# A change to a kernel

A Trainium2 kernel in raw Bass. Each change is traced through the code before it is run; then its result is given, and at the end why.

## The inputs

From the reference program:

~~~python
kernel_name = 'mk_conv_attn_hybrid_d4_conv_nhwc1024_r4_eb88f5'
~~~

The reference program's inputs, by name, type and shape:

~~~text
x: float32 [8, 16, 32, 256]
L0_conv_Wt: float32 [128, 256]
L0_conv_Wp: float32 [128, 256]
L0_conv_Wg: float32 [128, 256]
L0_conv_Ww: float32 [256, 128]
L0_conv_gamma: float32 [256]
L0_conv_beta: float32 [256]
L1_conv_Wt: float32 [128, 256]
L1_conv_Wp: float32 [128, 256]
L1_conv_Wg: float32 [128, 256]
L1_conv_Ww: float32 [256, 128]
L1_conv_gamma: float32 [256]
L1_conv_beta: float32 [256]
L2_attn_W_qkv: float32 [256, 384]
L2_attn_W_o: float32 [256, 256]
L2_ffn_proj_w: float32 [8, 256]
L2_ffn_proj_b: float32 [8]
L2_ffn_expert_bias: float32 [8]
L2_ffn_fc1_w: float32 [8, 512, 256]
L2_ffn_fc1_b: float32 [8, 512]
L2_ffn_fc2_w: float32 [8, 256, 512]
L2_ffn_fc2_b: float32 [8, 256]
L2_ffn_sh1_w: float32 [1024, 256]
L2_ffn_sh1_b: float32 [1024]
L2_ffn_sh2_w: float32 [256, 1024]
L2_ffn_sh2_b: float32 [256]
L3_attn_Wq: float32 [256, 256]
L3_attn_Wk: float32 [64, 256]
L3_attn_Wv: float32 [64, 256]
L3_attn_Wo: float32 [256, 256]
L3_attn_Wkc: float32 [4, 16]
L3_attn_Wg_slc: float32 [16, 256]
L3_attn_Wg_swa: float32 [16, 256]
L3_ffn_w1: float32 [8, 256, 1024]
L3_ffn_b1: float32 [8, 1024]
L3_ffn_w2: float32 [8, 1024, 256]
L3_ffn_b2: float32 [8, 256]
L3_ffn_gate_w: float32 [256, 8]
L3_ffn_gate_b: float32 [8]
L3_ffn_expert_biases: float32 [8]
~~~

## The kernel

This version passes the check below. Parts that the changes do not touch are left out, as marked.

~~~python
from contextlib import ExitStack
import numpy as np
import concourse.bass as bass
from concourse import mybir
F32 = mybir.dt.float32
F32R = mybir.dt.float32r
BF16 = mybir.dt.bfloat16
I32 = mybir.dt.int32
U32 = mybir.dt.uint32
ALU = mybir.AluOpType
ACT = mybir.ActivationFunctionType
AX = mybir.AxisListType
ds = bass.ds
P = 128
B, T, N, C = 8, 16, 32, 256
LAT = C // 2
S = T * N
TOK = B * S
KC = C // P
NT = TOK // P
TB = S // P
NH, NKV, HD = 16, 4, 16
GR = NH // NKV
E = 8
# ... lines 25 to 61 left out
    def __init__(self, engine, semaphore, base=0):
        self.engine, self.semaphore, self.base, self.n = engine, semaphore, base, 0
# ... lines 64 to 69 left out
class Net:
    def __init__(self, nc, ctx, dram):
        self.nc, self.ctx, self.dram = nc, ctx, dram
# ... lines 73 to 82 left out
    def sb(self, name, shape, dt, ctx=None):
        return (ctx or self.ctx).enter_context(self.nc.sbuf_tensor(name, shape, dt))
    def ps(self, name, shape, dt, ctx):
        return ctx.enter_context(self.nc.psum_tensor(name, shape, dt))
# ... lines 87 to 98 left out
        self.net, self.name, self.ctx, self.pairs = net, name, ctx, []
# ... lines 100 to 112 left out
def load_tokens(net, ahead):
    nc = net.nc
    with ExitStack() as ctx:
# ... lines 116 to 123 left out
        with nc.Block() as block:
# ... lines 125 to 138 left out
            def _(pe):
                pe.wait_ge(const_in, 16)
                def turn(b, p, first):
# ... lines 142 to 157 left out
            def _(act):
                with act.Fori(0, B // 2) as i:
                    for p in range(2):
                        act.wait_ge(turned_ready, i * 2 + p + 1)
                        act.activation(net.xT[:, 0, ds((i * 2 + p) * S, S)], turned[:, p, 0, :],
                                       ACT.Copy).then_inc(copied_a, 1)
# ... lines 164 to 200 left out
def conv_block(net, layer, to_tokens, weights, ahead=None):
    nc = net.nc
    n_ = f"L{layer}"
    with ExitStack() as ctx:
# ... lines 205 to 255 left out
        with nc.Block() as block:
# ... lines 257 to 261 left out
            def _(pe):
                weights.wait(pe)
                for j in range(3):
                    for k in range(KC):
                        bank, at = ((ps_s[:, 0, :], 2 * j + k) if 2 * j + k < 4 else (ps_s[:, 1, :], 2 * j + k - 4))
# ... lines 267 to 296 left out
                def score(b, p, first):
                    pe.wait_ge(proj_low, b * 3 + 2)
                    for kb in range(TB):
                        if not (first and kb < 2):
                            pe.wait_ge(masked, b * TB + kb - 1)
                        product(ps_s[:, kb % 2, :], cut(phi[p], every, slice(kb * P, (kb + 1) * P)),
                                cut(theta[p], every, every)).then_inc(scored, 1)
                def weigh(b, p, first):
# ... lines 305 to 334 left out
                if to_tokens:
                    def turn(b, p, first):
# ... lines 337 to 352 left out
            def _(act):
                def fetch(b, p, first):
                    if not first:
                        act.wait_ge(projected, b * 3 - 3)
                    act.activation(xb_parts[p][0][:, :, :], net.xT[:, :, ds(b * S, S)], ACT.Copy).then_inc(xb_ready, 1)
                def copy_projections(b, p, first):
                    for j, (src, dst) in enumerate(((ps_theta, theta), (ps_phi, phi), (ps_g, g))):
# ... lines 360 to 362 left out
                        act.activation(dst[p][0][:], src[:], ACT.Copy).then_inc(proj_copied, 1)
                def copy_st(b, p):
                    act.wait_ge(st_ready, b + 1)
                    act.activation(st[p][0][:, :], ps_st[:, :], ACT.Copy).then_inc(st_copied, 1)
                def copy_mixed(b, p, first):
                    if not first:
                        act.wait_ge(st_ready, b - 1)
                    for kb in range(TB):
                        act.wait_ge(masked, b * TB + kb + 1)
                        act.activation(mixed[p][0][:, kb, :], mixed_full[p][:, kb, :], ACT.Copy).then_inc(mixed_high, 1)
# ... lines 373 to 396 left out
                else:
# ... lines 398 to 402 left out
                    def take(b, p):
                        act.wait_ge(bn_turned, b + 1)
                        act.activation(net.x[:, ds(b * TB, TB), :], (ps_out, ps_s)[p][:, :, :].rearrange(
                            "p b (t c) -> p (b t) c", c=C), ACT.Copy).then_inc(bn_copied, 1)
# ... lines 407 to 415 left out
            def _(pool):
# ... lines 417 to 422 left out
                def low_mixed(b, p):
                    for kb in range(LOW_P):
                        pool.wait_ge(mixed_high, b * TB + kb + 1)
# ... lines 426 to 442 left out
            def _(dve):
# ... lines 444 to 455 left out
                def mask(b, p, first, tiles):
# ... lines 457 to 459 left out
                    for kb in tiles:
                        dve.wait_ge(scored, b * TB + kb + 1)
# ... lines 462 to 470 left out
                def low_projections(b, p, which):
                    for j in which:
                        src, dst = ((ps_theta, theta), (ps_phi, phi), (ps_g, g))[j]
# ... lines 474 to 480 left out
                def low_mixed(b, p):
                    for kb in range(LOW_P, TB):
                        dve.wait_ge(mixed_high, b * TB + kb + 1)
# ... lines 484 to 542 left out
        first, second = conv_weights(net, 0, ctx), conv_weights(net, 1, ctx)
        load_tokens(net, first)
        conv_block(net, 0, False, first, ahead=second)
        conv_block(net, 1, True, second)
def layer_norm(net, tag, ahead, to_dram=None):
    nc = net.nc
    with ExitStack() as ctx:
# ... lines 550 to 561 left out
        with nc.Block() as block:
# ... lines 563 to 587 left out
            def _(pe):
                def turn(b, p, first):
# ... lines 590 to 597 left out
                turn(0, 0, True)
                turn(1, 1, True)
                with pe.Fori(1, B // 2) as i:
                    for p in range(2):
                        turn(i * 2 + p, p, False)
            @block.scalar
            def _(act):
                act.wait_ge(sqrt_asked, 1)
                act.activation(root[:, :], root[:, :], ACT.Sqrt).then_inc(sqrt_done, 1)
                with act.Fori(0, B // 2) as i:
                    for p in range(2):
                        act.wait_ge(turned_ready, i * 2 + p + 1)
                        act.activation(net.xT[:, :, ds((i * 2 + p) * S, S)], turned[:, p, :, :],
                                       ACT.Copy).then_inc(copied, 1)
            @block.sync
            def _(sp):
                ahead.start(sp)
                if to_dram is not None:
                    rows = to_dram.rearrange("(u p) c -> p u c", p=P)
                    with sp.Fori(0, B // 2) as i:
                        for p in range(2):
                            sp.wait_ge(normed_ready, i * 2 + p + 1)
                            net.go_on(sp)
                            sp.dma_start(rows[:, ds((i * 2 + p) * TB, TB), :], normed[p][:, :, :]
# ... lines 622 to 639 left out
def project_plain(net, weights, ahead, scratch, values):
    nc = net.nc
    tag = "L2_qkv"
    KV = NKV * HD
    PAIRS = B // 2
    with ExitStack() as ctx:
# ... lines 646 to 653 left out
        ps_q = [net.ps(f"{tag}_ps_q{p}", [P, 2, S], F32, ctx) for p in range(2)]
        ps_k = net.ps(f"{tag}_ps_k", [P, S], F32, ctx)
        ps_v = net.ps(f"{tag}_ps_v", [P, S], F32, ctx)
        ps_turned = net.ps(f"{tag}_ps_turned", [P, TB, P], F32, ctx)
# ... lines 658 to 663 left out
        with nc.Block() as block:
            @block.sync
            def _(sp):
# ... lines 667 to 673 left out
                def store_k(i):
                    sp.wait_ge(k_low, i + 1)
                    for u in range(2):
                        at = (2 * i + u) * KV
                        sp.dma_start(scratch["k"][:, at:at + KV, :].rearrange("a r t -> r a t"),
# ... lines 679 to 689 left out
            def _(pe):
# ... lines 691 to 699 left out
                def project_pair(i, out, at):
                    for k in range(KC):
                        for u in range(2):
                            b = 2 * i + u
                            last = pe.matmul(out[64 * u:64 * u + 64, :], w[:, k, at:at + KV],
# ... lines 705 to 707 left out
                def turn(i):
# ... lines 709 to 714 left out
                for i in range(PAIRS):
                    project_q(2 * i)
                    if i:
                        turn(i - 1)
# ... lines 719 to 721 left out
                    project_pair(i, ps_v, C + KV).then_inc(v_ready, 1)
                turn(PAIRS - 1)
            @block.scalar
            def _(act):
                def high_q(b):
# ... lines 727 to 729 left out
                    act.activation(q_parts[b % 2][:, :, 0, :], ps_q[b % 2][:, :, :], ACT.Copy).then_inc(q_high, 1)
                def middle_q(b):
                    act.wait_ge(q_rested, b + 1)
                    act.activation(q_parts[b % 2][:, :, 1, :], q_rest[b % 2][:, :, :], ACT.Copy).then_inc(q_middle, 1)
                for i in range(PAIRS):
# ... lines 735 to 738 left out
                    act.activation(k_parts[i % 2][:, 0, :], ps_k[:, :], ACT.Copy).then_inc(k_high, 1)
# ... lines 740 to 742 left out
                    act.activation(k_parts[i % 2][:, 1, :], k_rest[:, :], ACT.Copy).then_inc(k_middle, 1)
# ... lines 744 to 746 left out
                    act.activation(v_full[i % 2][:, :], ps_v[:, :], ACT.Copy).then_inc(v_copied, 1)
                    middle_q(2 * i + 1)
            @block.vector
            def _(dve):
                weights.wait(dve)
                plain = weights.plain
                for k in range(KC):
                    dve.tensor_copy(w[:, k, 0:C].rearrange("p (g d h) -> p g d h", g=NKV, h=GR),
                                    plain[:, k, 0:C].rearrange("p (g h d) -> p g d h", g=NKV, h=GR))
# ... lines 756 to 787 left out
def project_rotary(net, weights, ahead, scratch, values, gates):
    nc = net.nc
    tag = "L3_qkv"
    KV = NKV * HD
# ... lines 792 to 794 left out
    with ExitStack() as ctx:
# ... lines 796 to 805 left out
        ps_q = [net.ps(f"{tag}_ps_q{p}", [P, 2, S], F32, ctx) for p in range(2)]
        ps_k = net.ps(f"{tag}_ps_k", [P, 2, S], F32, ctx)
        ps_vg = net.ps(f"{tag}_ps_vg", [VG, S], F32, ctx)
        ps_turned = net.ps(f"{tag}_ps_turned", [P, TB, P], F32, ctx)
# ... lines 810 to 818 left out
        order = ["k0", 0, 1, 2, 3, "k1", 4, 5, 6, 7]
        N_OF = len(order)
        DMAS = {n: 6 if isinstance(o, str) else 4 for n, o in enumerate(order)}
        def written_by(n):
            return 16 * sum(DMAS[m] for m in range(n % 3, n + 1, 3))
        def bank_of(n):
            o = order[n]
            return ps_k if isinstance(o, str) else ps_q[o % 2]
        with nc.Block() as block:
            @block.sync
            def _(sp):
                ahead.start(sp)
                for n, o in enumerate(order):
                    sp.wait_ge(low, n + 1)
                    src = parts[n % 3]
                    if isinstance(o, str):
                        at = 4 * int(o[1]) * KV
                        for a in range(3):
                            to = scratch["k"][a, at:at + 4 * KV, :].rearrange("(v c d) t -> c v d t", c=2, d=HD // 2)
                            for c in range(2):
                                sp.dma_start(to[c], src[:, a, c, :]).then_inc(written[n % 3], 16)
                    else:
                        for g in range(NKV):
                            sp.dma_start(scratch["q"][o * NKV + g, :, :].rearrange("(e r) t -> r e t", e=6),
                                         src[32 * g:32 * g + 32, :, :, :].rearrange("r a c t -> r (a c) t")).then_inc(written[n % 3], 16)
# ... lines 844 to 846 left out
            def _(pe):
# ... lines 848 to 855 left out
                def project_k(i, n):
                    if i:
                        pe.wait_ge(sined, order.index("k0") + 1)
# ... lines 859 to 867 left out
                def project_q(b):
                    if b >= 2:
                        pe.wait_ge(sined, order.index(b - 2) + 1)
# ... lines 871 to 882 left out
                def turn(b):
# ... lines 884 to 891 left out
                for n, o in enumerate(order):
                    if isinstance(o, str):
                        project_k(int(o[1]), n)
                    else:
                        project_q(o)
                        project_vg(o)
                        if o:
                            turn(o - 1)
                turn(B - 1)
            @block.scalar
            def _(act):
                def copy_vg(b):
# ... lines 904 to 906 left out
                    act.activation(vg_full[b % 2][:, :], ps_vg[:, :], ACT.Copy).then_inc(vg_copied, 1)
# ... lines 908 to 912 left out
                def split_high(n):
# ... lines 914 to 916 left out
                    act.activation(parts[n % 3][:, 0, :, :], turned_by[n % 2][:, :, :], ACT.Copy).then_inc(high, 1)
                def split_middle(n):
                    act.wait_ge(rested, n + 1)
                    act.activation(parts[n % 3][:, 1, :, :], rest[n % 2][:, :, :], ACT.Copy).then_inc(middle, 1)
                for n, o in enumerate(order):
# ... lines 922 to 931 left out
            def _(dve):
                weights.wait(dve)
                dve.wait_ge(w_turned, 1)
                for k in range(KC):
                    for c in range(2):
                        dve.tensor_copy(
                            w[:, k, c * P:(c + 1) * P].rearrange("p (g d h) -> p g d h", g=NKV, h=GR),
                            ps_k[:, k, 0:C].rearrange("p (g h c d) -> p c g d h", g=NKV, h=GR, c=2)[:, c])
# ... lines 940 to 943 left out
                def rotate(n):
                    o = order[n]
                    at = 2 if isinstance(o, str) else 0
# ... lines 947 to 950 left out
                    cosd, bank = turned_by[n % 2], bank_of(n)
                    if n >= 2:
                        dve.wait_ge(rested, n - 1)
                    dve.tensor_tensor(cosd[:, :, :], bank[:, :, :], rope[:, at:at + 1, :].to_broadcast([P, 2, S]),
# ... lines 955 to 957 left out
                    dve.tensor_tensor(sines[:, :, :], bank[:, :, :], rope[:, at + 1:at + 2, :].to_broadcast([P, 2, S]),
# ... lines 959 to 989 left out
                for n, o in enumerate(order):
# ... lines 991 to 997 left out
                            take_gates(o - 2)
                    if n:
                        take_low(n - 1)
                take_rest(N_OF - 1)
                take_values(B - 1)
                take_gates(B - 2)
                take_gates(B - 1)
                take_low(N_OF - 1)
def attention(net, layer, weights, scratch, values, gates, out):
    nc = net.nc
    tag = f"L{layer}_attn"
    U = B * NKV
    scale = float(HD) ** -0.5
# ... lines 1011 to 1017 stand in the diff
        q = [sb(f"q{j}", [P, GR, S], BF16) for j in range(4)]
        k = [sb(f"k{j}", [P, S], BF16) for j in range(4)]
        v = [sb(f"v{j}", [P, TB, 32]) for j in range(4)]
        probs = [sb(f"probs{j}", [P, UN, S]) for j in range(2)]
        ident16 = sb("ident16", [P, P], BF16)
        causal16 = sb("causal16", [P, P], BF16)
        top = [sb(f"top{j}", [P, GR, TB]) for j in range(2)]
# ... lines 1025 to 1035 stand in the diff
        tops_in = [sem(f"tops_in{j}") for j in range(4)]
        m_scored = sem("m_scored")
        m_reduced = sem("m_reduced")
        top_turned = sem("top_turned")
        top_hi = sem("top_hi")
        top_ready = sem("top_ready")
        t_scored = sem("t_scored")
        exped = sem("exped")
        v_ready = sem("v_ready")
        probs_ready = sem("probs_ready")
        pv_done = sem("pv_done")
        oT_ready = sem("oT_ready")
        o_turned = sem("o_turned")
        inv_step = sem("inv_step")
        o_done = sem("o_done")
        with nc.Block() as block:
            @block.sync
            def _(sp):
                def load(u, j):
                    for at, n in ((0, 3), (3, 2), (5, 1)):
                        sp.dma_start(q[j][at * HD:(at + n) * HD, :, :],
                                     scratch["q"][ds(u, 1), 0:n * HD * GR, :].rearrange("u (p h) t -> (u p) h t", h=GR)
                                     ).then_inc(loaded[j], 16)
                    for part, at, n in ((0, 0, 3), (1, 3, 2), (2, 5, 1)):
                        sp.dma_start(k[j][at * HD:(at + n) * HD, :],
                                     scratch["k"][part:part + 1, ds(u * HD, HD), :].broadcast_to([n, HD, S])
                                     ).then_inc(loaded[j], 16)
                def put_tops(u, j, first):
                    sp.wait_ge(top_ready, u + 1)
                    net.go_on(sp)
                    if not first:
                        sp.wait_ge(t_scored, (u - 3) * UN)
                    for a in range(2):
                        sp.dma_start(q[j][6 * HD + a:6 * HD + a + 1, :, :], top_rows[j % 2][:, a, :]
                                     ).then_inc(tops_in[j], 16)
                def unit(u, j, more=True):
                    if more:
                        sp.wait_ge(t_scored, u * UN)
                        net.go_on(sp)
                        load(u + 3, (j + 3) % 4)
                    put_tops(u + 1, (j + 1) % 4, False)
# ... lines 1077 to 1080 left out
                for u in range(1, 5):
                    sp.wait_ge(t_scored, u * UN)
                    load(u + 3, (u + 3) % 4)
                    put_tops(u + 1, (u + 1) % 4, u < 3)
                with sp.Fori(1, U // 4 - 1) as i:
                    for j in range(1, 5):
                        unit(i * 4 + j, j % 4)
                unit(U - 3, 1, False)
                unit(U - 2, 2, False)
            @block.gpsimd
            def _(pool):
# ... lines 1092 to 1095 left out
                def unit(u, j, first):
                    if not first:
                        pool.wait_ge(pv_done, u - 3)
                    pool.tensor_copy(v[j][:, :, 0:HD], values[:, ds(u, 1), :, :]).then_inc(v_ready, 1)
                    pool.wait_ge(exped, u * UN + UN)
                    net.go_on(pool)
                    pr = probs[j % 2]
                    keep_causal(pr[:, 0:GR, 0:P], [[0, GR], [1, P]])
                    keep_causal(pr[:, GR:2 * GR, 0:P], [[0, GR], [1, P]])
                    keep_causal(pr[:, GR:2 * GR, 3 * P:4 * P], [[0, GR], [1, P]])
                    keep_causal(pr[:, 8:10, :].rearrange("p c (r q) -> p (c r) q", r=2)[:, :, 0:P],
                                [[0, GR], [1, P]]).then_inc(probs_ready, 1)
                for u in range(4):
                    unit(u, u, True)
                with pool.Fori(1, U // 4) as i:
                    for j in range(4):
                        unit(i * 4 + j, j, False)
            @block.tensor
# ... lines 1114 to 1134 stand in the diff
                        pe.wait_ge(tops_in[j], (u - j) * 8 + 32)
                    if not (first and n < 2):
                        pe.wait_ge(exped, u * UN + n - 1)
                    bank = ps_t[:, n % 2, :]
                    pieces = {"A": [(r, 0, 0)], "B": [(r, 1, 0), (r, 3, 3 * P)], "C": [(r, 2, 0), (r + 1, 2, 2 * P)]}
                    for head, kb, at in pieces[kind]:
                        width = (TB - kb) * P
# ... lines 1142 to 1193 stand in the diff
                    for j in range(1, 5):
                        unit(i * 4 + j, j % 4)
# ... lines 1196 to 1204 stand in the diff
                def exponentials(u, j, first):
                    if not first:
                        act.wait_ge(pv_done, u - 1)
                    for n, unit in enumerate(order):
                        act.wait_ge(t_scored, u * UN + n + 1)
                        act.activation(probs[j % 2][:, place[unit], :], ps_t[:, n % 2, :], ACT.Exp,
                                       scale=scale).then_inc(exped, 1)
                def copy_out(u, j, first):
# ... lines 1213 to 1219 stand in the diff
                exponentials(2, 2, False)
                copy_out(1, 1, True)
                exponentials(3, 3, False)
                copy_out(2, 2, False)
                with act.Fori(1, U // 4) as i:
                    for j in range(4):
                        exponentials(i * 4 + j, j, False)
                        copy_out(i * 4 + j - 1, (j + 3) % 4, False)
                copy_out(U - 1, 3, False)
            @block.vector
            def _(dve):
                for j in range(4):
                    dve.memset(k[j][96:98, :], -1.0).then_inc(v_const, 1)
                    dve.memset(v[j][:, :, :], 0.0).then_inc(v_const, 1)
                dve.wait_ge(v_const, 8)
                for j in range(4):
                    dve.memset(v[j][:, :, HD:HD + 1], 1.0).then_inc(v_const, 1)
                dve.tensor_copy(ident16[:, :], net.ident[:, :]).then_inc(const_ready, 1)
# ... lines 1238 to 1262 stand in the diff
                def normalise(u, first):
                    dve.wait_ge(o_turned, u + 1)
                    heads = ps_o[:, :, :].rearrange("p t (h c) -> p t h c", h=GR)
                    n = 2 if layer == 3 else 1
                    if not first:
                        dve.wait_ge(o_done, u)
                    dve.reciprocal(inv[:, :, :], heads[:, :, :, HD]).then_inc(inv_step, 1)
                    dve.wait_ge(inv_step, u * n + 1)
                    if layer == 3:
                        dve.tensor_tensor(inv[:, :, :], inv[:, :, :], gates[:, ds(u, 1), :, :].rearrange(
                            "p u t h -> p (u t) h"), ALU.mult).then_inc(inv_step, 1)
                        dve.wait_ge(inv_step, u * n + 2)
                    dve.tensor_tensor(out[:, ds(u, 1), :, :].rearrange("p u t (h d) -> p (u t) h d", h=GR),
                                      heads[:, :, :, 0:HD],
# ... lines 1277 to 1291 stand in the diff
                unit(0, 0, turn=False, first_tops=True)
                unit(1, 1, turn=False)
                unit(2, 2, first_norm=True)
                unit(3, 3)
                unit(4, 0)
                with dve.Fori(1, U // 4 - 1) as i:
                    for j in range(1, 5):
                        unit(i * 4 + j, j % 4)
                unit(U - 3, 1)
                unit(U - 2, 2, maxima=False)
                unit(U - 1, 3, maxima=False, tops=False)
                normalise(U - 2, False)
                normalise(U - 1, False)
def out_weights(net, layer, ctx):
# ... lines 1306 to 1310 left out
def project_out(net, layer, weights, heads):
    nc = net.nc
    tag = f"L{layer}_wo"
    with ExitStack() as ctx:
# ... lines 1315 to 1318 left out
        rows = [sb(f"rows{p}", [P, TB, C]) for p in range(2)]
        rowsT = [sb(f"rowsT{p}", [P, KC, S]) for p in range(2)]
        turned = net.ps(f"{tag}_turned", [P, KC, S], F32, ctx)
        w_ps = net.ps(f"{tag}_w_ps", [P, KC, C], F32, ctx)
        proj = [net.ps(f"{tag}_proj{p}", [P, TB, C], F32, ctx) for p in range(2)]
# ... lines 1324 to 1330 left out
        with nc.Block() as block:
            @block.tensor
            def _(pe):
# ... lines 1334 to 1341 left out
                def turn(b, p, first):
# ... lines 1343 to 1345 left out
                    for c in range(KC):
                        for t in range(TB):
                            last = pe.transpose(turned[:, c, t * P:(t + 1) * P], rows[p][:, t, c * P:(c + 1) * P],
# ... lines 1349 to 1359 left out
                turn(0, 0, True)
                turn(1, 1, False)
                project(0, 0, True)
                turn(2, 0, False)
                project(1, 1, True)
                with pe.Fori(1, B // 2 - 1) as i:
                    for p in range(2):
                        turn(i * 2 + p + 1, 1 - p, False)
                        project(i * 2 + p, p, False)
                turn(B - 1, 1, False)
# ... lines 1370 to 1372 left out
            def _(act):
                def gather(b, p, first):
                    if not first:
                        act.wait_ge(turned_ready, b - 1)
                    act.activation(rows[p][:, :, :].rearrange("p t (g c) -> p g t c", g=NKV),
                                   heads[:, ds(b * NKV, NKV), :, :], ACT.Copy).then_inc(rows_ready, 1)
                def copy(b, p, first):
# ... lines 1380 to 1382 left out
                    act.activation(rowsT[p][:, :, :], turned[:, :, :], ACT.Copy).then_inc(copied, 1)
# ... lines 1384 to 1404 left out
def attention_block(net, layer):
    with ExitStack() as ctx:
        values = net.sb(f"L{layer}_values", [P, B * NKV, TB, HD], F32, ctx)
        heads = net.sb(f"L{layer}_heads", [P, B * NKV, TB, GR * HD], F32, ctx)
        gates = net.sb(f"L{layer}_gates", [P, B * NKV, TB, GR], F32, ctx) if layer == 3 else None
        scratch = {"q": net.nc.dram_tensor(f"L{layer}_q_parts", (B * NKV, 3 * GR * HD, S), BF16).ap(),
                   "k": net.nc.dram_tensor(f"L{layer}_k_parts", (3, B * NKV * HD, S), BF16).ap()}
# ... lines 1412 to 1447 left out
    ahead.before = ahead.tile("before", [P, P], dram["c_before"])
# ... lines 1449 to 1454 left out
def route(net, layer, constants, tables, early_loads=(), shared=None):
# ... lines 1456 to 1458 left out
    with ExitStack() as ctx:
# ... lines 1460 to 1480 left out
        w_in, bias_z, bias_row, before = constants.w_in, constants.bias_z, constants.bias_row, constants.before
        expert_no, lane, dummy = constants.expert_no, constants.lane, constants.dummy
        z, sig, key, first, second, chosen, tmp, weights = (
            late(n, by_tile) for n in ("z", "sig", "key", "first", "second", "chosen", "tmp", "weights"))
# ... lines 1485 to 1507 left out
        ps_wide = net.ps(f"{tag}_ps_wide", [P, 2, S], F32, ctx)
        ps_out = net.ps(f"{tag}_ps_out", [P, 2, 2, S], F32, ctx)
        ps_count = net.ps(f"{tag}_ps_count", [P, S], F32, ctx)
        ps_tab = net.ps(f"{tag}_ps_tab", [P, S], F32, ctx)
        NP = NT * E
        if shared is not None:
            shared.banks(ps_wide, ps_out)
# ... lines 1515 to 1529 left out
        with nc.Block() as block:
# ... lines 1531 to 1540 left out
            def _(pe):
# ... lines 1542 to 1592 left out
                else:
# ... lines 1594 to 1597 left out
                    for n in range(shared.STEPS):
# ... lines 1599 to 1603 left out
                        elif n == COUNT_AT + BITS + 1:
                            count_level()
                        elif n == PAIRS_AT:
                            count_pairs()
                        elif 0 <= n - PLACE_AT < NT // 2:
# ... lines 1609 to 1612 left out
            def _(act):
                for h in range(2):
                    act.wait_ge(z_ready, h + 1)
                    act.activation(z_rows[h], ps_wide[:, h, :], ACT.Copy).then_inc(z_copied, 1)
# ... lines 1617 to 1621 left out
            def _(dve):
# ... lines 1623 to 1644 left out
                did(dve.tensor_reduce(total[:, 0:1], before[:, :], AX.X, ALU.add))
# ... lines 1646 to 1648 left out
                half = [P, 4, TB, E]
                for h in range(2):
                    last = dve.tensor_tensor(
                        z[:, h * 4 * TB:(h + 1) * 4 * TB, :].rearrange("p (g t) e -> p g t e", g=4),
                        ps_out[:, 0, h, :].rearrange("p (t g e) -> p g t e", g=4, e=32)[:, :, :, 0:E],
                        bias_z[:, :].unsqueeze(1).unsqueeze(1).to_broadcast(half), ALU.add)
# ... lines 1655 to 1666 left out
                if layer == 2:
# ... lines 1668 to 1671 left out
                    did(dve.tensor_reduce(total[:, :], sig[:, :, :], AX.X, ALU.add))
# ... lines 1673 to 1680 left out
                for n, one_hot in enumerate((first, second)):
                    wait()
                    did(dve.tensor_reduce(best[:, :], key[:, :, :], AX.X, ALU.max))
# ... lines 1684 to 1688 left out
                    did(dve.tensor_reduce(where_[:, :], tmp[:, :, :], AX.X, ALU.min))
# ... lines 1690 to 1704 left out
                did(dve.tensor_reduce(total[:, :], weights[:, :, :], AX.X, ALU.add))
# ... lines 1706 to 1716 left out
                def place_pairs():
# ... lines 1718 to 1743 left out
                    if layer == 3:
                        did(dve.tensor_reduce(tile_exp[:, 0:EXPERT_TILES], tile_cmp[:, :, :], AX.X, ALU.add))
# ... lines 1746 to 1776 left out
                if layer == 2:
# ... lines 1778 to 1782 left out
                    for i in range(BITS):
# ... lines 1784 to 1788 left out
                        with nc.allow_low_precision(reason="counts up to 32 are exact"):
                            dve.tensor_reduce(count16[:, :], over[:, :, :], AX.X, ALU.add).then_inc(level_asked, 1)
# ... lines 1791 to 1802 left out
                    with nc.allow_low_precision(reason="counts up to 32 are exact"):
                        dve.tensor_reduce(count16[:, :], over[:, :, :], AX.X, ALU.add).then_inc(level_asked, 1)
# ... lines 1805 to 1885 left out
class SharedExpert:
# ... lines 1887 to 1890 left out
        self.net = net
# ... lines 1892 to 1919 left out
    def banks(self, wide, out):
        self.hidden, self.out = wide, out
    def load(self, sp):
        dram, net = self.net.dram, self.net
# ... lines 1924 to 1928 left out
        with net.nc.allow_non_contiguous_dma(reason="bias columns"):
# ... lines 1930 to 1934 left out
    def turn_weights(self, pe):
        ident = self.net.ident
        for h in range(2):
# ... lines 1938 to 1945 left out
            for j in range(4):
                for k in range(KC):
                    at = (j % 2) * C + k * P
# ... lines 1949 to 1990 left out
    def activate(self, act):
# ... lines 1992 to 1998 left out
        for g, ((high, low), full) in enumerate(self.weight_groups()):
            act.wait_ge(self.turned, g + 1)
            act.activation(high, full, ACT.Copy).then_inc(self.w_high, 1)
        act.wait_ge(self.b1_in, 16)
        for n in range(self.STEPS):
# ... lines 2004 to 2012 left out
            act.activation(self.hidden_parts[r][0][:, :], self.full[r][:, :], ACT.Copy).then_inc(self.h_high, 1)
# ... lines 2014 to 2055 left out
        self.net = net
# ... lines 2057 to 2063 left out
        net = self.net
# ... lines 2065 to 2069 left out
def staged_experts(net, rows, total, tables, staged):
    nc = net.nc
    tag = "L3_experts"
    FC = FF3 // P
# ... lines 2074 to 2079 left out
    with ExitStack() as ctx:
# ... lines 2081 to 2105 left out
        with nc.Block() as block:
# ... lines 2107 to 2199 left out
            def _(act):
                def split_w1(i):
# ... lines 2202 to 2206 left out
                    for k in range(KC):
                        act.activation(w1[p][0][:, k, :], staged.w1[p][:, k, :], ACT.Copy).then_inc(w1_high, 1)
                def split_w2(i):
                    p, half = i % 2, FC // KC
# ... lines 2211 to 2214 left out
                    for k in range(KC):
                        at = slice(k * half, (k + 1) * half)
                        act.activation(w2[p][0][:, at, :], staged.w2[p][:, at, :], ACT.Copy).then_inc(w2_high, 1)
                def split_x(i):
# ... lines 2219 to 2221 left out
                    act.activation(xT[i % 2][0][:, :, :], ps_x[:, :, :], ACT.Copy).then_inc(x_high, 1)
# ... lines 2223 to 2252 left out
            def _(dve):
# ... lines 2254 to 2259 left out
                def split_w2(i):
                    p, half = i % 2, FC // KC
                    for k in range(KC):
                        at = slice(k * half, (k + 1) * half)
# ... lines 2264 to 2271 left out
                def split_h(i):
                    high, low = hT[i % 2]
                    for h in range(PAIRS):
                        at = slice(2 * h, 2 * h + 2)
# ... lines 2276 to 2278 left out
                def weigh(i):
# ... lines 2280 to 2308 left out
def roomy_experts(net, rows, total, tables):
    nc = net.nc
    tag = "L2_experts"
    FF, FC = 512, 4
# ... lines 2313 to 2319 left out
    with ExitStack() as ctx:
# ... lines 2321 to 2350 left out
        def split_of(e, q):
# ... lines 2352 to 2354 left out
            at = 2 * (q - KC)
            return [part[:, at:at + 2, :].rearrange("p j c -> p (j c)") for part in w2[p]]
        with nc.Block() as block:
# ... lines 2358 to 2408 left out
            def _(pe):
# ... lines 2410 to 2417 left out
                def turn_w(e, q):
# ... lines 2419 to 2422 left out
                    for n in range(4):
                        if q < KC:
                            src = up_in[e % 2][:, n, q * P:(q + 1) * P]
                        else:
                            j, k = 2 * (q - KC) + n // 2, n % 2
                            src = down_in[e % 2][:, k, j * P:(j + 1) * P]
# ... lines 2429 to 2478 left out
            def _(act):
                def split_w(e, q):
                    act.wait_ge(w_turned, 4 * e + q + 1)
                    act.activation(split_of(e, q)[0], ps_w[:, :], ACT.Copy).then_inc(w_high, 1)
                def split_x(i):
# ... lines 2484 to 2486 left out
                    act.activation(xT[i % 2][0][:, :, :], ps_x[:, :, :], ACT.Copy).then_inc(x_high, 1)
# ... lines 2488 to 2493 left out
                def split_h(i, j):
# ... lines 2495 to 2497 left out
                    act.activation(hT[i % 2][0][:, j, :], full[i % 2][:, j, :], ACT.Copy).then_inc(h_high, 1)
# ... lines 2499 to 2519 left out
            def _(dve):
# ... lines 2521 to 2535 left out
                def weigh(i):
# ... lines 2537 to 2579 left out
def ffn_block(net, layer, total):
    tag = f"L{layer}_moe"
    rows = net.nc.dram_tensor(f"{tag}_rows", (TOK, C), F32).ap()
# ... lines 2583 to 2600 left out
        net = Net(nc, ctx, dram)
# ... lines 2602 to 2623 left out
~~~

## The check

Each version is built for the chip and then run in the instruction-level simulator with its race detector on. The run must end, and the outputs must be finite and agree with the reference within bounds. A version can fail by a data race, a semaphore race, a deadlock, NaN or inf, wrong values, a read of memory that it has not written, or a refusal by the build. The simulator fills memory that was never written with NaN and refuses most reads of bytes that still belong to an earlier tile.

## Change 1, to the kernel above

~~~diff
--- before.py
+++ after.py
@@ -1011,7 +1011,13 @@
     order = [("A", 0), ("B", 0), ("A", 1), ("B", 1), ("C", 0), ("A", 2), ("B", 2), ("A", 3), ("B", 3), ("C", 2)]
     place = {("A", r): r for r in range(GR)} | {("B", r): GR + r for r in range(GR)} | {("C", 0): 8, ("C", 2): 9}
     UN = len(order)
-    TURN_AT, WEIGH_AT = 3, (4, 6, 8, 9)
+    sweeps = [[[(0, 3, 0)], [(1, 3, 0)]],
+              [[(0, 2, 0), (0, 0, 3 * P)], [(1, 2, 0), (1, 0, 3 * P)]],
+              [[(0, 1, 0), (1, 1, 2 * P)], [(2, 1, 0), (3, 1, 2 * P)]],
+              [[(2, 3, 0)], [(3, 3, 0)]],
+              [[(2, 2, 0), (2, 0, 3 * P)], [(3, 2, 0), (3, 0, 3 * P)]]]
+    SW = len(sweeps)
+    TOPS_AT, TURN_AT, WEIGH_AT = 2, 5, (4, 6, 8, 9)
     with ExitStack() as ctx:
         sb = lambda name, shape, dt=F32: net.sb(f"{tag}_{name}", shape, dt, ctx)
         sem = lambda name: net.sem(f"{tag}_{name}")
@@ -1025,11 +1031,11 @@
         top_rows = [sb(f"top_rows{j}", [GR * TB, 2, P], BF16) for j in range(2)]
         oT = [sb(f"oT{j}", [P, S]) for j in range(2)]
         inv = sb("inv", [P, TB, GR])
-        ps_m = net.ps(f"{tag}_ps_m", [P, 2, S], F32, ctx)
+        ps_m = net.ps(f"{tag}_ps_m", [P, 2, 2, S], F32, ctx)
         ps_t = net.ps(f"{tag}_ps_t", [P, 2, S], F32, ctx)
-        ps_v = net.ps(f"{tag}_ps_v", [P, 2, S], F32, ctx)
+        ps_v = net.ps(f"{tag}_ps_v", [P, S], F32, ctx)
         ps_o = net.ps(f"{tag}_ps_o", [P, TB, P], F32, ctx)
-        ps_top = net.ps(f"{tag}_ps_top", [P, S], F32, ctx)
+        ps_top = ps_o[0:GR * TB, 0, :]
         const_ready = sem("const_ready")
         v_const = sem("v_const")
         loaded = [sem(f"loaded{j}") for j in range(4)]
@@ -1114,21 +1120,20 @@
             def _(pe):
                 pe.wait_ge(const_ready, 2)
                 pe.wait_ge(v_const, 12)
-                def max_unit(u, j, n, first):
-                    kind, r = order[n]
-                    if n == 0:
+                def max_bank(u, j, n, half, first):
+                    if n == 0 and half == 0:
                         pe.wait_ge(loaded[j], (u - j) * 24 + 96)
-                    if not (first and n < 2):
-                        pe.wait_ge(m_reduced, u * UN + n - 1)
-                    bank = ps_m[:, n % 2, :]
-                    pieces = {"A": [(r, 3, 0)], "B": [(r, 2, 0), (r, 0, 3 * P)], "C": [(r, 1, 0), (r + 1, 1, 2 * P)]}
-                    for head, qb, at in pieces[kind]:
+                    if half == 0 and not (first and n < 2):
+                        pe.wait_ge(m_reduced, u * SW + n - 1)
+                    bank = ps_m[:, (j + n) % 2, half, :]
+                    for head, qb, at in sweeps[n][half]:
                         width = (qb + 1) * P
                         pe.matmul(bank[:, at:at + width], q[j][0:96, head, qb * P:(qb + 1) * P], k[j][0:96, 0:width],
                                   start=True, stop=False)
                         last = pe.matmul(bank[:, at + width - P:at + width], ident16[:, :], causal16[:, :],
                                          start=False, stop=True)
-                    last.then_inc(m_scored, 1)
+                    if half:
+                        last.then_inc(m_scored, 1)
                 def exp_unit(u, j, n, first):
                     kind, r = order[n]
                     if n == 0:
@@ -1142,52 +1147,54 @@
                         last = pe.matmul(bank[:, at:at + width], k[j][0:98, kb * P:(kb + 1) * P],
                                          q[j][0:98, head, kb * P:S], start=True, stop=True)
                     last.then_inc(t_scored, 1)
-                def turn_tops(u, j):
-                    pe.wait_ge(m_reduced, u * UN + UN)
-                    pe.transpose(ps_top[0:GR * TB, 0:P], top[j % 2][:, :, :].rearrange("p h t -> p (h t)"),
+                def turn_tops(u, j, first):
+                    pe.wait_ge(m_reduced, u * SW + SW)
+                    if not first:
+                        pe.wait_ge(o_done, u - 3)
+                    pe.transpose(ps_top, top[j % 2][:, :, :].rearrange("p h t -> p (h t)"),
                                  net.ident[:, :]).then_inc(top_turned, 1)
                 def weigh_values(u, j, kb, first):
                     if kb == 0:
                         pe.wait_ge(probs_ready, u + 1)
                         pe.wait_ge(v_ready, u + 1)
                         if not first:
-                            pe.wait_ge(oT_ready, u - 1)
+                            pe.wait_ge(oT_ready, u)
                     pr = probs[j % 2]
                     for r in range(GR):
                         src = {0: pr[:, r, :], 1: pr[:, GR + r, 0:3 * P],
                                2: pr[:, 8 + r // 2, (r % 2) * 2 * P:(r % 2 + 1) * 2 * P],
                                3: pr[:, GR + r, 3 * P:4 * P]}[kb]
-                        last = pe.matmul(ps_v[32 * r:32 * r + 32, j % 2, kb * P:S], v[j][:, kb, :], src,
+                        last = pe.matmul(ps_v[32 * r:32 * r + 32, kb * P:S], v[j][:, kb, :], src,
                                          start=kb == 0, stop=kb == TB - 1, tile_position=(0, 32 * r))
                     if kb == TB - 1:
                         last.then_inc(pv_done, 1)
-                def turn_out(u, j, first):
+                def turn_out(u, j, tops=True):
                     pe.wait_ge(oT_ready, u + 1)
-                    if not first:
-                        pe.wait_ge(o_done, u)
+                    if tops:
+                        pe.wait_ge(top_ready, u + 4)
                     for t in range(TB):
                         last = pe.transpose(ps_o[:, t, :], oT[j % 2][:, t * P:(t + 1) * P], net.ident[:, :])
                     last.then_inc(o_turned, 1)
-                def unit(u, j, maxima=True, tops=True, weigh=True, turn=True, first=False, first_turn=False,
+                def unit(u, j, maxima=True, tops=True, weigh=True, turn=True, first=False, first_tops=False,
                          first_weigh=False):
                     for n in range(UN):
                         if maxima:
-                            max_unit(u + 2, (j + 2) % 4, n, False)
+                            max_bank(u + 2, (j + 2) % 4, n // 2, n % 2, False)
                         exp_unit(u, j, n, first)
-                        if n == 0 and tops:
-                            turn_tops(u + 1, (j + 1) % 4)
+                        if n == TOPS_AT and tops:
+                            turn_tops(u + 1, (j + 1) % 4, first_tops)
                         if n == TURN_AT and turn:
-                            turn_out(u - 2, (j + 2) % 4, first_turn)
+                            turn_out(u - 2, (j + 2) % 4, tops)
                         if n in WEIGH_AT and weigh:
                             weigh_values(u - 1, (j + 3) % 4, WEIGH_AT.index(n), first_weigh)
                 for u in range(2):
-                    for n in range(UN):
-                        max_unit(u, u, n, u == 0)
+                    for n in range(2 * SW):
+                        max_bank(u, u, n // 2, n % 2, u == 0)
                     if u == 0:
-                        turn_tops(0, 0)
-                unit(0, 0, weigh=False, turn=False, first=True)
-                unit(1, 1, turn=False, first_weigh=True)
-                unit(2, 2, first_turn=True, first_weigh=True)
+                        turn_tops(0, 0, True)
+                unit(0, 0, weigh=False, turn=False, first=True, first_tops=True)
+                unit(1, 1, turn=False, first_tops=True, first_weigh=True)
+                unit(2, 2, first_tops=True)
                 unit(3, 3)
                 unit(4, 0)
                 with pe.Fori(1, U // 4 - 1) as i:
@@ -1196,9 +1203,11 @@
                 unit(U - 3, 1)
                 unit(U - 2, 2, maxima=False)
                 unit(U - 1, 3, maxima=False, tops=False)
+                pe.wait_ge(o_done, U - 2)
                 turn_out(U - 2, 2, False)
                 for kb in range(TB):
                     weigh_values(U - 1, 3, kb, False)
+                pe.wait_ge(o_done, U - 1)
                 turn_out(U - 1, 3, False)
             @block.scalar
             def _(act):
@@ -1213,7 +1222,7 @@
                     act.wait_ge(pv_done, u + 1)
                     if not first:
                         act.wait_ge(o_turned, u - 1)
-                    act.activation(oT[j % 2][:, :], ps_v[:, j % 2, :], ACT.Copy).then_inc(oT_ready, 1)
+                    act.activation(oT[j % 2][:, :], ps_v[:, :], ACT.Copy).then_inc(oT_ready, 1)
                 exponentials(0, 0, True)
                 exponentials(1, 1, True)
                 copy_out(0, 0, True)
@@ -1238,25 +1247,25 @@
                 weights.wait(dve)
                 dve.tensor_copy(causal16[:, :], weights.causal[:, :]).then_inc(const_ready, 1)
                 def reduce(u, j, n, first):
-                    kind, r = order[n]
                     if n == 0 and not first:
                         dve.wait_ge(top_turned, u - 1)
-                    dve.wait_ge(m_scored, u * UN + n + 1)
-                    bank, t = ps_m[:, n % 2, :], top[j % 2]
-                    if kind == "A":
-                        last = dve.tensor_reduce(t[:, r, 3:4], bank, AX.X, ALU.max)
-                    elif kind == "B":
-                        dve.tensor_reduce(t[:, r, 2:3], bank[:, 0:3 * P], AX.X, ALU.max)
-                        last = dve.tensor_reduce(t[:, r, 0:1], bank[:, 3 * P:4 * P], AX.X, ALU.max)
+                    dve.wait_ge(m_scored, u * SW + n + 1)
+                    banks, t = ps_m[:, (j + n) % 2, :, :], top[j % 2]
+                    head, block, _ = sweeps[n][0][0]
+                    if block == 3:
+                        last = dve.tensor_reduce(t[:, head:head + 2, 3], banks, AX.X, ALU.max)
+                    elif block == 2:
+                        dve.tensor_reduce(t[:, head:head + 2, 2], banks[:, :, 0:3 * P], AX.X, ALU.max)
+                        last = dve.tensor_reduce(t[:, head:head + 2, 0], banks[:, :, 3 * P:4 * P], AX.X, ALU.max)
                     else:
-                        last = dve.tensor_reduce(t[:, r:r + 2, 1], bank.rearrange("p (h k) -> p h k", h=2),
+                        last = dve.tensor_reduce(t[:, :, 1], banks.rearrange("p b (h k) -> p (b h) k", h=2),
                                                  AX.X, ALU.max)
                     last.then_inc(m_reduced, 1)
                 def split_tops(u, j, first):
                     dve.wait_ge(top_turned, u + 1)
                     if not first:
                         dve.wait_ge(tops_in[(j + 2) % 4], (u - 2 - (j + 2) % 4) * 8 + 32)
-                    rows, src = top_rows[j % 2], ps_top[0:GR * TB, 0:P]
+                    rows, src = top_rows[j % 2], ps_top
                     dve.tensor_copy(rows[:, 0, :], src).then_inc(top_hi, 1)
                     dve.wait_ge(top_hi, u + 1)
                     dve.tensor_tensor(rows[:, 1, :], src, rows[:, 0, :], ALU.subtract).then_inc(top_ready, 1)
@@ -1277,15 +1286,15 @@
                                       inv[:, :, :].unsqueeze(3).to_broadcast([P, TB, GR, HD]),
                                       ALU.mult).then_inc(o_done, 1)
                 def unit(u, j, maxima=True, tops=True, turn=True, first_tops=False, first_norm=False):
-                    for n in range(UN):
+                    for n in range(SW):
                         if maxima:
                             reduce(u + 2, (j + 2) % 4, n, False)
                         if n == 1 and tops:
                             split_tops(u + 1, (j + 1) % 4, first_tops)
-                        if n == TURN_AT + 1 and turn:
+                        if n == 3 and turn:
                             normalise(u - 2, first_norm)
                 for u in range(2):
-                    for n in range(UN):
+                    for n in range(SW):
                         reduce(u, u, n, True)
                     if u == 0:
                         split_tops(0, 0, True)
~~~

### Trace

**Step 1. Hunks in order.**
- Constants: `sweeps` (5 entries of two halves), `SW` = 5, `TOPS_AT` = 2, `TURN_AT` = 5; `WEIGH_AT` is unchanged.
- PSUM: `ps_m` goes from 2 to 4 banks, `ps_v` from 2 to 1, and `ps_top` becomes `ps_o[0:16, 0, :]`.
- PE `max_unit` becomes `max_bank`: `m_scored` and `m_reduced` count sweeps.
- PE `turn_tops` gains a wait on `o_done`. `weigh_values` waits `oT_ready` for u rather than u - 1. `turn_out` swaps its `o_done` wait for `top_ready`, under `tops`.
- PE unit, prologue and tail: new flags, and two `o_done` waits in the tail.
- ACT `copy_out` reads the single `ps_v` bank.
- DVE `reduce` reads two banks at once, `split_tops` reads the new `ps_top`, and the unit runs 5 trips with `normalise` at n == 3.

**Step 2. Bank total.** In 2 KiB banks: `ps_m` 4, `ps_t` 2, `ps_v` 1, `ps_o` 1 ([P, 4, 128] fp32), which gives 8. The 16 KiB per partition is exactly full, as it was before (2+2+2+1+1). It fits.

**Step 3. Is each maximum taken over the right columns?** Sweep 0 puts head 0, block 3 in half 0 and head 1 in half 1. `t[:, 0:2, 3]` is [P, 2], and the reduction of [P, 2, 512] gives [P, 2]. Sweep 3 does heads 2 and 3. Sweeps 1 and 4 put block 2 in columns 0:384 and block 0 in 384:512, matching the two slices. Sweep 2 holds heads 0, 1 then 2, 3 in pieces of 256, and `(b h)` orders them 0..3 for `t[:, :, 1]`. All 16 entries are written. VectorE has one PSUM input here and writes SBUF, which is legal.

**Step 4. Accumulation in `ps_m`.** Each piece is a start matmul followed at once by its causal addition. A later start in the bank clears bits, but the earlier piece is already complete and its data stays. The masked values are right.

**Step 5. Reuse of `ps_m`.** The global sweep is s = 5u + n. The slot (j + n) % 2 equals s % 2, since j and u share parity. The wait `m_reduced >= u*SW + n - 1` says sweeps 0..s-2 are reduced. For u=0, n=2 it is 1; for u=1, n=0 it is 4 (s=5, sweep 3 done). Half 1 follows half 0 on the same queue, and `m_scored` rises on half 1, after both halves because matmuls complete in order. DVE waits s + 1. This closes.

**Step 6. Can `ps_v` with one bank be overwritten early?** `weigh_values(u)` waits `oT_ready >= u`, so `copy_out(u-1)` is done. Unit 1 handles u=0 with `first_weigh`; unit 2 handles u=1 and waits for 1. ACT runs `exponentials(1)`, `copy_out(0)`, `exponentials(2)`. `copy_out(0)` needs `pv_done >= 1`, given at n=9 of PE unit 1. PE unit 2 reaches n=4 without blocking it. In the tail, `weigh_values(U-1)` waits U-1, given by `copy_out(U-2)`, which needs `o_turned >= U-3`, reached in unit U-2. No cycle and no overlap.

**Step 7. Does the shared `ps_o` bank deadlock?** In unit u, PE at n=2 runs `turn_tops(u+1)`, waiting for `m_reduced` 5(u+2) and `o_done` u-2. Those reductions end in DVE unit u-1, after `normalise(u-3)`. At n=5 `turn_out(u-2)` waits `top_ready >= u+2`, which is `split_tops(u+1)`. DVE reaches it after `reduce(u+2, 1)`, whose banks PE issued at n=2 and n=3. PE can therefore advance, and `normalise(u-2)` follows later.

**Step 8. Does each new `turn_tops` overwrite tops still being read?** `exp_unit(u, n=0)` waits `tops_in[j]`, whose DMA waited for `top_ready >= u+1`, so `split_tops(u)` has finished reading before `turn_tops(u+1)`. Units 0, 1 and 2 need no `o_done`: no `turn_out` has run. Unit 3 writes tops of 4 and waits `o_done >= 1`, covering `normalise(0)`.

**Step 9. Who protects `normalise` from the next `turn_out`?** The removed lines were `if not first: pe.wait_ge(o_done, u)`. In a middle unit, say u=10, `turn_out(8)` overwrites what `normalise(7)` read; `turn_tops(11)` earlier in that unit waited `o_done >= 8`. The order is indirect, through `turn_tops`, and holds whenever `tops` is true. U = 32, so it holds for units 3 to 30.

**Step 10. Unit U-1 = 31.** It is `unit(U - 1, 3, maxima=False, tops=False)`. No `turn_tops` is issued, so no `o_done` wait. At n=5 it calls `turn_out(29, 1, False)`, which waits only `oT_ready >= 30`. It writes all of `ps_o`. The previous occupant is `turn_out(28)` from unit 30, read by `normalise(28)`: the reciprocal and the final multiply both read `heads`. The needed fact is `o_done >= 29`. The last `o_done` wait issued by PE was in unit 30, `turn_tops(31)`, for 28.

**Step 11. Does another chain supply that order?** In DVE unit 30 `split_tops(31)` precedes `normalise(28)`, so `top_ready` 32 and the `tops_in` wait of `exp_unit(31, 0)` only prove the former. `m_reduced` ended earlier. `oT_ready` 30 comes from `copy_out(29)`, which waits for `pv_done` 30 and `o_turned` 28, both PE increments. `exped` comes from ACT, fed by `t_scored` and `pv_done`. `probs_ready` comes from Pool after `exped`. None waits on `o_done`. The added `pe.wait_ge(o_done, U - 2)` stands after unit 31, before `turn_out(30)`, and so comes too late. PE may write `ps_o` while VectorE reads the same bank and quadrants. The Trainium skill's PSUM page says hardware does not arbitrate this and raises a collision error.

**Step 12. The remaining places.** The tail waits 30 before `turn_out(30)` and 31 before `turn_out(31)`, covering `normalise(29)` and `normalise(30)`. The body of `go_on` and lines 1077 to 1080 are left out; they sit on the sync and Pool queues. The printed PE waits show no path from the end of `normalise(28)`.

**Step 13. Weighing.** Shapes, bank counts, sweep counts and the steady loop close. The one fault is the dropped `o_done` wait in the last unit. In time, `normalise(28)` would probably finish long before n=5 of unit 31, so values may be right, but no semaphore orders the read before the write and the race detector should report it. The forecast is a data race on `ps_o` between `turn_out(U-3)` and `normalise(U-4)`.

Verdict before the run: it fails with a data race (chance of passing: 10 in 100).

### Result

The version failed with a data race.

~~~text
PsumBankConflict: PSUM bank conflict (core 0): PE WRITE(L2_attn_ps_o) and the earlier DVE READ(L2_attn_ps_o) both use PSUM bank 7, partitions 0-31, and nothing orders them: the earlier instruction is DVE instruction #773 and engine PE is only synchronized with DVE instructions through #771.
Prior Instruction I-5409 : DVE TensorTensor wait:S[L2_attn_inv_step]>=29 out=[dt.float32@L2_heads_set+7168:[[8192, 128], [1, 256]]] in=[dt.float32@L2_attn_ps_o_set:[[512, 128], [32, 16], [1, 16]], dt.float32@L2_attn_inv_set:[[16, 128], [1, 16], [0, 16]]] op=AluOpType.mult  update:S[L2_attn_o_done]++1
Current Instruction I-4682 :  PE Matmult wait:S[L2_attn_oT_ready]>=30 out=[dt.float32@L2_attn_ps_o_set:[[512, 128], [1, 128]]] in=[dt.float32@ident_set:[[128, 128], [1, 128]], dt.float32@L2_attn_oT1_set:[[512, 128], [1, 128]]] start_tensor_calc=True stop_tensor_calc=True is_transpose=True tile_size=(128, 128) tile_position=(0, 0) 
~~~

## Trying a fix

Step 10 found it: `S[L2_attn_oT_ready]>=30` marks `turn_out(29)` in unit 31, and `S[L2_attn_inv_step]>=29` marks the final multiply of `normalise(28)`, DVE #773, beyond PE's known #771. `turn_out` needs `o_done >= u` whenever `tops` is false.

~~~diff
--- before.py
+++ after.py
@@ -1173,4 +1173,6 @@
                     if tops:
                         pe.wait_ge(top_ready, u + 4)
+                    else:
+                        pe.wait_ge(o_done, u)
                     for t in range(TB):
                         last = pe.transpose(ps_o[:, t, :], oT[j % 2][:, t * P:(t + 1) * P], net.ident[:, :])
~~~

In unit 31 PE now waits for `o_done` 29, the increment of the named multiply, before it writes `ps_o`. `normalise(28)` needs only `o_turned` 29, from unit 30, so the wait cannot close a cycle. The two tail calls merely repeat their waits for 30 and 31. No memory is added, and both layers take the same path. A second fault hidden behind this one is the main risk, but the printed counts close, so a pass is likely. Chance of passing: 91 in 100.

The patched version passed the check.

The pass confirms that the `else` wait orders `turn_out(29)` behind `normalise(28)` in the check, and the check finds no second fault; the patched version was not run on a chip. Beside `o_turned` 29, `normalise(28)` also waits for VectorE's own `o_done` 28 and `inv_step`; neither needs `turn_out(29)`, so the new wait still closes no cycle. It cures the fault and keeps the whole change. All it leaves over is repetition: the tail's two separate `o_done` waits now ask for counts that `turn_out` waits for itself.

## Why change 1 failed

The deciding rule, from the Trainium skill's PSUM page and the message, is that two engines on one bank and quadrant need an order. Before the change every `turn_out` except the first had its own `pe.wait_ge(o_done, u)`. The page says hardware does not arbitrate: an overlap raises `PSUM_COLLISION` and mostly corrupts the read. A chip run would be harmed whenever the two overlap; how often they would was not run.

The trace in hindsight. The forecast before the run was right. Steps 10 and 11 decided it: they counted 29 needed against 28 waited for, and looked through PE's other waits for another chain. Step 12 names left-out lines, `go_on` and those on the sync queue, but the finding does not rest on them. Step 13's view that the read "would probably finish long before" is a guess about timing that no run tests. The patched version keeps the shared `ps_top`, the single `ps_v` bank and the two-bank reductions, so its pass supports steps 3, 5, 6, 7 and 8 in the simulator.

To carry over. When a direct wait before reusing a PSUM bank is replaced by order inherited from another call, list the reuses which that call does not precede, such as those in peeled units where a flag switches it off, compare the last count waited for with the count the reuse needs, and look for another chain that still gives the order.
